# A change to a kernel

A Trainium2 kernel in raw Bass. Each change is traced through the code before it is run; then its result is given, and at the end why.

## The inputs

The reference program's inputs, by name, type and shape:

~~~text
x: float32 [128, 64, 128]
ctx_1024: float32 [128, 64, 128]
mask_BxS2_if1: int32 [128, 64]
mask_Bx1xSxS2_ik1: int32 [128, 1, 64, 64]
g_xattn: float32 [2]
g_ffn: float32 [2]
L0_xattn_Wq: float32 [128, 128]
L0_xattn_bq: float32 [128]
L0_xattn_Wk: float32 [128, 128]
L0_xattn_bk: float32 [128]
L0_xattn_Wv: float32 [128, 128]
L0_xattn_bv: float32 [128]
L0_xattn_Wo: float32 [128, 128]
L0_xattn_bo: float32 [128]
L0_ffn_gate_w: float32 [64, 128]
L0_ffn_gate_bias: float32 [64]
L0_ffn_eg_w: float32 [64, 64, 128]
L0_ffn_eu_w: float32 [64, 64, 128]
L0_ffn_ed_w: float32 [64, 128, 64]
L0_ffn_sg_w: float32 [128, 128]
L0_ffn_su_w: float32 [128, 128]
L0_ffn_sd_w: float32 [128, 128]
L1_xattn_Wq: float32 [128, 128]
L1_xattn_Wk: float32 [128, 128]
L1_xattn_Wv: float32 [128, 128]
L1_xattn_Wo: float32 [128, 128]
L1_xattn_bo: float32 [128]
L1_ffn_gate_w: float32 [8, 128]
L1_ffn_gate_up_proj: float32 [8, 1024, 128]
L1_ffn_down_proj: float32 [8, 128, 512]
~~~

## The kernel

This version passes the check below. Parts that the changes do not touch are left out, as marked.

~~~python
from contextlib import ExitStack
import numpy as np
import concourse.bass as bass
from concourse import mybir
F32 = mybir.dt.float32
F32R = mybir.dt.float32r
BF16 = mybir.dt.bfloat16
I32 = mybir.dt.int32
ACT = mybir.ActivationFunctionType
ALU = mybir.AluOpType
AX = mybir.AxisListType
P = 128
B, S, H = 128, 64, 128
HEADS, HD = 16, 8
HP = HEADS // 2
PAIRS = B * S // P
TILES = B * S // 512
NT = 4
# ... lines 19 to 27 left out
CHUNKS = WEIGHTED + 1
HBUFS = 3
# ... lines 30 to 32 left out
ROUTED = 8
DENSE = TILES - ROUTED
ROUTED_PAIRS = ROUTED * NT
# ... lines 36 to 50 left out
def need(eng, sem, value, before=0):
    if isinstance(value, int) and value <= 0:
        return
    eng.wait_ge(sem, value + before)
# ... lines 55 to 82 left out
def build(nc, A, rotary, out):
# ... lines 84 to 89 left out
    with stack:
# ... lines 91 to 94 left out
        x_res = sb("x_res", [P, PAIRS, H])
        stats = sb("stats", [P, PAIRS, 6])
        mean = sb("mean", [P, PAIRS])
        rstd = sb("rstd", [P, PAIRS])
# ... lines 99 to 106 left out
        tanh_g = sb("tanh_g", [P, 4])
# ... lines 108 to 122 left out
        down = sb("down", [P, CHUNKS, P])
        w_nat = down[:, 0:4, :]
        wo_nat = down[:, 4:6, :].rearrange("p h (c g d) -> p h c g d", c=2, g=HP)
        bias_row = down[0:1, 6:8, :]
        bias_perm = down[0:1, 8:12, :].rearrange("p (a q) h -> p a q h", a=2)
# ... lines 128 to 132 left out
        earlier = sb("earlier", [P, P], BF16)
# ... lines 134 to 159 left out
        x_norm = [area(H) for _ in range(2)]
# ... lines 161 to 178 left out
        gated = [area(512) for _ in range(2)]
        hidden = [area(512) for _ in range(HBUFS)]
        wide_weight = [stage[i][:].rearrange("p c h -> p (c h)") for i in range(WBUFS)]
        y_t = area(512)
        xm_norm = area(NT, H)
# ... lines 184 to 192 left out
        rt_gkeys = area(NT, 8)
        rt_keys = area(NT, 8)
        rt_sum = area(NT)
        rt_rsum = area(NT)
        place_all = area(ROUTED_PAIRS, E0)
        weight_all = area(ROUTED_PAIRS, E0)
        rows_so_far = area(E0)
        chosen_bf = area(NT * E0 // 2).bitcast(BF16)
        assert spot[0] <= 10480, spot
        xs_norm = sb("xs_norm", [P, ROUTED_PAIRS, H])
        keys = wqk[:, 0:2, :].rearrange("p a h -> p (a h)").rearrange("p (n k) -> p n k", k=8)
        row_of = wqk[:, 2:4, :].rearrange("p a h -> p (a h)").bitcast(I32).rearrange("p (n k) -> p n k", k=8)
        weight_of = cos_sin[:].rearrange("p a b s -> p (a b s)")[:, 0:ROUTED_PAIRS * TOP0]
# ... lines 206 to 211 stand in the diff
        in_blocks_t = y_t[0:E0, 160:224].bitcast(BF16)
        begun = y_t[0:E0, 224:352].bitcast(BF16)
        odd_expert = y_t[:, 0:ROW_BLOCKS].bitcast(I32)
        block_expert = y_t[0:1, 256:256 + ROW_BLOCKS].rearrange("p (n b) -> p n b", b=QUAD)
        pack = [y_t[0:1, 64 * i:64 * i + QUADS] for i in range(2)]
        at_row, in_block, in_quad, quad_row = [y_t[:, 64 * i:64 * i + 64].bitcast(I32)
                                               .rearrange("p (n k) -> p n k", k=8) for i in range(4)]
        q_in = [xs_norm[:, QUAD * i:QUAD * i + QUAD, :] for i in range(4)]
        q_y = [xs_norm[:, 16 + QUAD * i:16 + QUAD * i + QUAD, :] for i in range(4)]
        q_silu = [silu_g[i][:, 0:256].rearrange("p (b i) -> p b i", b=QUAD) for i in range(2)]
        q_hidden = [gated[i].rearrange("p (b t i) -> p b t i", b=QUAD, t=2) for i in range(2)]
        q_hidden_t = [hidden[i].rearrange("p (b s) -> p b s", b=QUAD) for i in range(2)]
        weight_t = sb("weight_t", [P, 256])
# ... lines 225 to 235 left out
        chosen = [area(PAIRS, E1) for _ in range(TOP1)]
# ... lines 237 to 260 left out
        ps_a, ps_b, ps_c, ps_d = ps
# ... lines 262 to 266 left out
        logits_ps, shared_gate_ps, shared_up_ps, shared_y_ps = ps_a, ps_b, ps_c, ps_d
# ... lines 268 to 270 left out
        norm_link = sem("norm_step")
        fill_done = sem("rows_filled")
        consts = sem("consts_built")
        const_dma = sem("constants_loaded")
        x_in = [sem(f"x_loaded{c}") for c in range(4)]
        bias_link = sem("bias_rotated")
        out_done = sem("out_stored")
        staged = [sem(f"weights_staged{i}") for i in range(STAGES)]
        tanh_done = sem("tanh_of_gates")
        names_attn = ["small_in", "w_turned", "wo_arranged", "bias_turned", "attn_ready",
                      "stats_done", "cleared",
                      "x_norm", "ctx0", "ctx1", "keep0", "keep1", "turned_in", "xc_t", "projected", "v_projected", "rot_terms",
                      "rot_sum", "q_halves", "k_rot", "k_blocks", "v_blocks", "masked", "qk", "row_max", "shifted", "exp",
                      "p_turned", "probs_t", "pv", "rsum", "heads_out", "heads_turned", "heads_t", "y", "x_mid",
                      "x_new"]
        names_moe = ["w_turned", "w_hi", "w_lo", "w_down", "router_in",
                     "sentinels", "stats_done",
# ... lines 288 to 294 stand in the diff
        sa = [{n: sem(f"a_{n}") for n in names_attn}]
        sa.append(dict(sa[0], stats_done=sem("a1_stats_done")))
        BEFORE = [dict.fromkeys(names_attn, 0), dict.fromkeys(names_attn, PAIRS)]
        BEFORE[1].update(small_in=160, w_turned=3, wo_arranged=2, attn_ready=1, cleared=10, q_halves=2 * PAIRS,
                         k_blocks=2 * PAIRS, v_blocks=2 * PAIRS, masked=2 * PAIRS, heads_out=2 * PAIRS,
                         ctx0=8 * PAIRS, ctx1=8 * PAIRS, keep0=16 * PAIRS, keep1=16 * PAIRS)
        names_sparse = ["w_turned", "w_hi", "w_lo", "w_down", "router_in", "stats_done",
                        "x_norm", "x_turned", "x_t", "logits", "exp", "rt", "rows",  "scattered0",
                        "scattered1", "block_in0", "block_in1", "b_turned", "x_hi", "x_lo", "gate_up", "silu",
                        "hidden", "h_turned", "h_t", "y", "y_kept", "y_out0", "y_out1", "y_in0", "y_in1", "mixed",
                        "x_new"]
        sm = [{n: sem(f"m{L}_{n}") for n in (names_moe, names_sparse)[L]} for L in range(2)]
        weights_dram = [nc.dram_tensor(f"token_weights{i}", [64, 512], F32).ap() for i in range(2)]
        rows_dram = nc.dram_tensor("expert_rows", [BLOCKS * P, H + 1], F32).ap()
# ... lines 309 to 312 left out
        def experts_done(eng):
            eng.wait_ge(sm[0]["x_new"], TILES)
# ... lines 315 to 333 left out
        def attn_stream(eng, L, s):
# ... lines 335 to 339 left out
            def step(p):
# ... lines 341 to 347 left out
                if L == 0:
                    eng.dma_start(fill[:, bass.ds(p.times(per_pair), per_pair), :],
                                  filler[:, 0:H].unsqueeze(1).to_broadcast([P, per_pair, H]))\
                       .then_inc(sm[0]["rows_filled"], 16)
# ... lines 352 to 359 left out
        def stage_jobs(L):
            jobs = []
            if L == 0:
                for kind, w, shared in (("gate", "eg_w", "sg_w"), ("up", "eu_w", "su_w"), ("down", "ed_w", "sd_w")):
                    full, sh = A[f"L0_ffn_{w}"], A[f"L0_ffn_{shared}"]
                    for j in range(8):
                        if kind == "down":
# ... lines 367 to 371 left out
            else:
                gup, dp = A["L1_ffn_gate_up_proj"], A["L1_ffn_down_proj"]
                for kind in ("gate", "up", "down"):
                    for e in range(8):
                        if kind == "down":
# ... lines 377 to 382 left out
        def split(L, kind):
            return kind != "down"
# ... lines 385 to 387 left out
        def moe_loads(eng, L, m):
# ... lines 389 to 395 left out
            for j, (src, n, kind, c) in enumerate(stage_jobs(L)):
# ... lines 397 to 399 left out
                if kind == "down" and L == 0 and n == 4:
                    dst = dst.rearrange("p c (e i) -> p (c e) i", e=2)
                elif n == 1 or (kind == "down" and L == 1):
                    dst = dst.rearrange("p c h -> p (c h)")
                eng.dma_start(dst, src).then_inc(staged[buf], 16)
        def sparse_sync(eng, m):
# ... lines 406 to 419 left out
            def finish(c):
                par = c.parity()
                if c.has():
                    need(eng, m["x_new"], c.n(-1))
# ... lines 424 to 426 left out
                if c.has(-2):
                    need(eng, m["x_new"], c.n(-1))
                    eng.dma_start(o_dram[:, bass.ds(c.times(2 * NT, -2), 2 * NT), :],
                                  x_res[:, bass.ds(c.times(2 * NT, -2), 2 * NT), :]).then_inc(out_done, 16)
# ... lines 431 to 435 left out
        def dense_sync(eng, m):
# ... lines 437 to 443 left out
            def spread_weight(t, c):
                g = (t - ROUTED) * WEIGHTED + c
                if g >= WBUFS:
                    t0, c0 = divmod(g - WBUFS, WEIGHTED)
                    need(eng, m["hidden"], chunks(ROUTED + t0, c0 + 1))
# ... lines 449 to 469 left out
            for first, last in SEGMENTS:
# ... lines 471 to 477 left out
                if last + 1 < TILES:
                    for c in range(WBUFS):
                        spread_weight(last + 1, c)
                    eng.wait_ge(m["sent"], 16 * ROUTED_PAIRS * TOP0)
                    run_quads(quad, QUADS + 5)
        @block.sync
        def _(sp):
            sp.dma_start(cos_sin[:], rotary).then_inc(const_dma, 16)
            attn_loads(sp, 0, sa[0])
            for c in range(4):
                sp.dma_start(x_res[:, 16 * c:16 * c + 16, :], x_dram[:, 16 * c:16 * c + 16, :]).then_inc(x_in[c], 16)
# ... lines 489 to 495 left out
        def attn_pool(eng, L, s):
# ... lines 497 to 510 left out
            def step(p):
                if p.has(-2):
                    need(eng, s["x_mid"], p.n(-1), had["x_mid"])
                    need(eng, s["k_blocks"], p.times(2, 2) if p.has(1) else 2 * PAIRS, had["k_blocks"])
                    row = x_res[:, bass.ds(p.n(-2), 1), :].squeeze(1)
                    g.tensor_tensor(row, row, bias_o[:], ALU.add).then_inc(s["x_new"], 1)
                if p.has(2):
# ... lines 518 to 525 left out
                        for half in range(2):
                            rows = slice(S * half, S * half + S)
                            g.tensor_tensor(q_halves[par][rows, :, half, :],
                                            rot_sum[rows, 0, :].rearrange("p (b s) -> p b s", b=2),
                                            bias_rot[rows, 0], ALU.add).then_inc(s["q_halves"], 1)
                        need(eng, s["q_halves"], p.times(2, 3), had["q_halves"])
                    need(eng, s["k_rot"], p.n(3), had["k_rot"])
                    need(eng, s["qk"], p.n(1), had["qk"])
                    need(eng, s["x_new"], p.n(-1), had["x_new"])
                    for b in range(2):
                        g.tensor_tensor(k_blocks[par][:, b],
                                        k_rot[par][:, S * b:S * b + S].unsqueeze(1).to_broadcast([P, HP, S]),
                                        half_mask[:].unsqueeze(2).to_broadcast([P, HP, S]), ALU.mult)\
                         .then_inc(s["k_blocks"], 1)
# ... lines 540 to 545 stand in the diff
            g.memset(rt_group, ABSENT).then_inc(m["sentinels"], 1)
# ... lines 547 to 552 stand in the diff
                    eng.wait_ge(m["rows"], n // QUARTER + 1)
                for k in range(TOP0):
                    eng.indirect_dma_start(sent_dram, bass.IndirectOffsetOnAxis(ap=row_of[:, n, k:k + 1], axis=0),
                                           xs_norm[:, n, :], None).then_inc(m["sent"], 16)
            for r in range(4):
                eng.wait_ge(m[f"q_out{r}"], 16 * QUADS // 4)
            for n in range(ROUTED_PAIRS):
                r = n % RINGS
                if n >= RINGS:
                    eng.wait_ge(m["mixed"], TOP0 * (n - RINGS + 1))
                for k in range(TOP0):
                    eng.indirect_dma_start(xs_norm[:, TOP0 * r + k, :], None, back_dram,
                                           bass.IndirectOffsetOnAxis(ap=row_of[:, n, k:k + 1], axis=0))\
                       .then_inc(m[f"back{r}"], 16)
# ... lines 567 to 668 left out
        def attn_pe(eng, L, s):
# ... lines 670 to 673 left out
            def step(p):
# ... lines 675 to 714 left out
                if p.has(3):
                    q = p.parity(3)
                    need(eng, s["x_norm"], p.n(4), had["x_norm"])
# ... lines 718 to 720 left out
                    t.transpose(ps_a[:, 0:P], x_norm[q], ident[:])
# ... lines 722 to 773 left out
        def dense_pe(eng, m):
# ... lines 775 to 780 left out
            def turn_x(t, dst):
                x = xs_norm[:, NT * t:NT * t + NT, :] if t < ROUTED else xm_norm
                for q in range(NT):
                    mm = t_.transpose(dst[:, P * q:P * q + P], x[:, q, :], ident[:])
                mm.then_inc(m["x_turned"], 1)
# ... lines 786 to 789 left out
                    for n, (a, b) in enumerate(((x_hi, router_hi), (x_lo, router_hi), (x_hi, router_lo))):
                        mm = t_.matmul(dst[:, E * q:E * q + E], a[t % 2][:, toks], b[:, 0:E],
                                       start=(n == 0), stop=(n == 2))
                mm.then_inc(m["logits"], 1)
            def turn_weights(t):
                need(eng, m["rt"], RT * (t + 1))
                for q in range(0, NT, 2):
                    mm = t_.transpose(misc_ps[:, E * q:E * q + P],
                                      rt_weight[:, q:q + 2, :].rearrange("p q e -> p (q e)"), ident[:])
                mm.then_inc(m["weights_turned"], 1)
            def shared(t):
                need(eng, m["silu"], t)
                need(eng, m["hidden"], t)
                three_passes(shared_gate_ps[:], gate_hi, gate_lo, WEIGHTED, t % 2)
# ... lines 804 to 810 stand in the diff
                mm.then_inc(m["down"], 1)
            def rank(t):
                need(eng, m["chosen"], t + 1)
                need(eng, m["placed"], 3 * (t - 1))
                ranks, counts = place_ps[t % 2][:, 0:NT * E], place_ps[t % 2][:, NT * E:NT * E + E]
                by_pair = chosen_bf.rearrange("p (q e) -> p q e", q=NT)
                t_.matmul(ranks, earlier[:], chosen_bf, start=True, stop=False, skip_group_check=True)
                for q in range(NT - 1):
                    t_.matmul(ranks[:, E * (q + 1):], all_ones[:],
                              by_pair[:, q:q + 1, :].to_broadcast([P, NT - 1 - q, E]), start=False, stop=(q == NT - 2),
                              skip_group_check=True)
                for q in range(NT):
                    mm = t_.matmul(counts, all_ones[:], by_pair[:, q, :], start=(q == 0), stop=(q == NT - 1),
                                   skip_group_check=True)
# ... lines 825 to 830 stand in the diff
                t_.matmul(misc_ps[:, P:P + E], in_blocks_t, earlier[0:E, 0:E], start=True, stop=True)
                t_.matmul(misc_ps[0:E, P + E:P + E + 1], earlier[0:E, 0:E], in_blocks_t[:, 0:1], start=True, stop=True)\
                  .then_inc(m["turned_tables"], 1)
                need(eng, m["tables"], 7)
                t_.matmul(misc_ps[:, 256:256 + ROW_BLOCKS], all_ones[0:E, :], begun, start=True, stop=True)\
                  .then_inc(m["turned_tables"], 1)
            def hook(t, c):
                if c == 2 and (t - 1 >= ROUTED) and t not in [first for first, _ in SEGMENTS]:
                    need(eng, m["y_kept"], t - ROUTED)
                    need(eng, m["weight_t"], t - ROUTED + 1)
                    turn_y()
                if t + 1 == TILES:
                    return
                if c == 6:
                    need(eng, m["x_norm"], t + 2)
                    need(eng, m["x_new"], t)
# ... lines 847 to 856 left out
            def gate_up(t, c):
# ... lines 858 to 860 left out
                need(eng, m["gated"], chunks(t, c - 2) - ROUTED)
                three_passes(gate_ps[c % 3], gate_hi, gate_lo, c, t % 2)
                three_passes(up_ps[c % 3], up_hi, up_lo, c, t % 2).then_inc(m["gate_up"], 1)
            def down_product(t, c):
                need(eng, m["hidden"], chunks(t, c + 1))
                if c == 0:
                    need(eng, m["y_kept"], t - ROUTED)
                t_.matmul(y_ps[:], down[:, c, :], hidden[c % HBUFS], start=(c == 0), stop=(c == C - 1))\
                  .then_inc(m["down"], 1)
# ... lines 870 to 886 left out
            def quad(j):
# ... lines 888 to 908 left out
                if j.has(-1):
                    need(eng, m["q_hidden_t"], j.n())
                    need(eng, m["q_y_kept"], j.n(-2))
                    for b in range(QUAD):
                        toks = slice(P * b, P * b + P)
                        mm = t_.matmul(q_y_ps[j.ring(2, -1)][:, toks], q_hidden_t[j.ring(2, -1)][:, b, :],
                                       down[:, bass.ds(packed[at - 1] // (2 * E ** b) % (E // 2), 1), :].squeeze(1),
# ... lines 916 to 924 left out
            eng.wait_ge(sa[0]["x_new"], PAIRS)
# ... lines 926 to 928 left out
            for t in range(ROUTED + 1):
                need(eng, m["x_norm"], t + 1)
                need(eng, m["x_lo"], t - 1)
                turn_x(t, turned_ps[t % 2])
                need(eng, m["squashed"], t)
                logits(t, logits_ps)
                if t > 0:
                    shared_down(t - 1)
                if t < ROUTED:
                    shared(t)
                if t > 0:
                    rank(t - 1)
            turn_tables()
            need(eng, m["tables"], 9)
# ... lines 943 to 949 stand in the diff
                    need(eng, m["silu"], chunks(last + 1))
                    need(eng, m["gated"], chunks(last + 1) - ROUTED)
                    eng.wait_ge(m["tables"], TABLES)
                    load_experts(0)
                    for j in range(2):
                        turn_quad(Step(0, j, QUADS, 4))
                need(eng, m["y_kept"], last - ROUTED + 1)
                need(eng, m["weight_t"], last - ROUTED + 2 if last + 1 < TILES else DENSE)
                turn_y()
                if last + 1 < TILES:
                    run_quads(quad, QUADS)
                    need(eng, m["q_y_kept"], QUADS)
                    need(eng, m["q_hidden_t"], QUADS)
        def sparse_pe(eng, m):
            t_ = nc.tensor
            def turn_and_route(t):
                par = t.parity()
                if t.has():
                    need(eng, m["x_norm"], t.n(1))
# ... lines 969 to 971 left out
                    mm.then_inc(m["x_turned"], 1)
# ... lines 973 to 998 left out
            def step(j):
# ... lines 1000 to 1003 left out
                if j.has(-2):
                    need(eng, m["hidden"], j.n(-1))
# ... lines 1006 to 1009 left out
                if j.has(-3):
                    need(eng, m["h_t"], j.n(-2))
                    need(eng, m["y_kept"], j.n(-3))
                    for c in range(4):
                        mm = t_.matmul(ps_b[:, 0:P], b_hidden_t[j.parity(-3)][:, P * c:P * c + P],
                                       down[:, bass.ds(first_down + c, 1), :].squeeze(1),
# ... lines 1016 to 1018 left out
                if j.has():
                    need(eng, m["x_lo"], j.n(1))
                    need(eng, m["silu"], j.n(-1))
                    need(eng, m["hidden"], j.n(-1))
# ... lines 1023 to 1073 left out
        def moe_act_setup(eng, L, m):
# ... lines 1075 to 1081 left out
            for j, (_, n, kind, c) in enumerate(stage_jobs(L)):
                eng.wait_ge(m["w_turned"], j + 2)
                dst = {"gate": gate_hi, "up": up_hi, "down": down}[kind]
                ins = a.copy(dst[:, c:c + n, :].rearrange("p c h -> p (c h)"), setup_ps[j % 4][:, 0:P * n])
                ins.then_inc(m["w_hi" if split(L, kind) else "w_down"], 1)
        def dense_act(eng, m):
            a = nc.scalar
            C, E = CHUNKS, EXPERTS[0]
            def keep_y(t):
                need(eng, m["down"], chunks(t, C))
                need(eng, m["y_turned"], t - ROUTED)
                a.copy(y_t, y_ps[:]).then_inc(m["y_kept"], 1)
            def split_x(t, src):
                need(eng, m["x_turned"], t + 1)
# ... lines 1096 to 1106 left out
            def slot(t, c, last):
# ... lines 1108 to 1112 left out
                if nxt:
                    u, k = nxt
                    need(eng, m["gate_up"], chunks(u, k + 1))
                    need(eng, m["gated"], chunks(u, k - 1) - ROUTED)
# ... lines 1117 to 1124 left out
            def split_quad(j):
                need(eng, m["q_turned"], j.n(1))
                need(eng, m["q_both"], j.n(-1))
                a.copy(x_hi[1 + j.ring(2)][:], q_turned_ps[j.ring(2)]).then_inc(m["q_hi"], 1)
            def quad(j):
                if j.has():
                    need(eng, m["q_both"], j.n(1))
                    need(eng, m["q_hidden"], j.n(-1))
                    a.activation(q_silu[j.ring(2)], q_both_ps[j.ring(2)].rearrange("p (b a i) -> p b a i", b=QUAD, a=2)
                                 [:, :, 0, :], ACT.Silu).then_inc(m["q_silu"], 1)
                if j.has(2):
                    split_quad(Step(j.i, j.off + 2, QUADS, 4))
                if j.has(-1):
                    r = j.ring(4, -1)
# ... lines 1139 to 1148 stand in the diff
                    a.activation(silu_g[t % 2], shared_gate_ps[:], ACT.Silu).then_inc(m["silu"], 1)
            keep_weights(ROUTED)
            need(eng, m["hidden"], ROUTED)
            for first, last in SEGMENTS:
                run_segment(slot, first, last)
                keep_y(last)
                if last + 1 < TILES:
                    need(eng, m["gated"], chunks(last + 1) - ROUTED)
                    for j in range(2):
                        split_quad(Step(0, j, QUADS, 4))
                    run_quads(quad, QUADS)
                    need(eng, m["q_hidden"], QUADS)
        def sparse_act(eng, m):
            a = nc.scalar
            std(eng, 3)
            def keep_x(t):
                par = t.parity()
                need(eng, m["x_turned"], t.n(1))
# ... lines 1167 to 1176 left out
            def step(j):
                keep_rows(Step(j.i, j.off + 1, BLOCKS))
                if j.has():
                    need(eng, m["gate_up"], j.n(1))
                    need(eng, m["hidden"], j.n(-1))
# ... lines 1182 to 1189 left out
        def _(act):
            for L in range(2):
                if L == 0:
                    act.wait_ge(sa[0]["small_in"], SMALL[0])
                    nc.scalar.activation(tanh_g[:], gates[:], ACT.Tanh).then_inc(tanh_done, 1)
# ... lines 1195 to 1198 left out
        def layer_norm_scales(eng, s, k):
# ... lines 1200 to 1202 left out
            v.tensor_tensor(ln_tmp[:, 0, :], me, mo, ALU.subtract).then_inc(norm_link, 1)
            v.tensor_tensor(ln_tmp[:, 1, :], qe, qo, ALU.add).then_inc(norm_link, 1)
            v.tensor_tensor(mean[:], me, mo, ALU.add).then_inc(norm_link, 1)
            eng.wait_ge(norm_link, 7 * k + 3)
            v.scalar_tensor_tensor(ln_tmp[:, 2, :], ln_tmp[:, 0, :], 0.25, ln_tmp[:, 0, :], ALU.mult, ALU.mult)\
             .then_inc(norm_link, 1)
            v.tensor_scalar(mean[:], mean[:], 0.5, None, ALU.mult).then_inc(norm_link, 1)
            v.tensor_scalar(ln_tmp[:, 1, :], ln_tmp[:, 1, :], 1.0 / H, EPS, ALU.mult, ALU.add)\
             .then_inc(norm_link, 1)
            eng.wait_ge(norm_link, 7 * k + 6)
            v.tensor_tensor(ln_tmp[:, 2, :], ln_tmp[:, 2, :], ln_tmp[:, 1, :], ALU.add).then_inc(var_done, 1)
            eng.wait_ge(std_done, k + 1)
            v.reciprocal(rstd[:], ln_tmp[:, 0, :]).then_inc(norm_link, 1)
            eng.wait_ge(norm_link, 7 * k + 7)
        def attn_dve_setup(eng, L, s):
# ... lines 1218 to 1228 left out
            if L == 0:
# ... lines 1230 to 1236 left out
                for ab in range(2):
                    for half in range(2):
                        dst = bias_perm[:, ab].rearrange("p q (h r j) -> p q h r j", h=HEADS, r=2)
                        for q in range(2):
                            ins = v.tensor_copy(dst[:, q, :, half, :], rows[:, q, :, (half + ab) % 2, :])
                        ins.then_inc(s["bias_turned"], 1)
# ... lines 1243 to 1247 left out
            for b in range(2):
                rows = slice(S * b, S * b + S)
                v.tensor_scalar(wo[rows, b].rearrange("p a b -> p (a b)"), ps_b[rows, 0:2 * P],
                                tanh_g[rows, L:L + 1], None, ALU.mult)
            last = v.tensor_scalar(bias_o[:], bias_o[:], tanh_g[:, L:L + 1], None, ALU.mult)
# ... lines 1253 to 1268 left out
        def moe_dve_setup(eng, L, m):
            v = nc.vector
            if L == 0:
# ... lines 1272 to 1274 left out
                v.tensor_tensor(router_lo[:], misc_ps[:, 0:E], router_hi[:].bitcast(F32), ALU.subtract)\
                 .then_inc(m["w_lo"], 1)
            split_weights(eng, L, m)
        def split_weights(eng, L, m):
            v = nc.vector
            n_lo = 0
            for j, (_, n, kind, c) in enumerate(stage_jobs(L)):
# ... lines 1282 to 1286 left out
                v.tensor_tensor(lo[:, c:c + n, :].rearrange("p c h -> p (c h)"), setup_ps[j % 4][:, 0:P * n],
                                hi[:, c:c + n, :].bitcast(F32).rearrange("p c h -> p (c h)"), ALU.subtract)\
                 .then_inc(m["w_lo"], 1)
        def attn_dve(eng, L, s):
# ... lines 1291 to 1294 left out
            def step(p):
# ... lines 1296 to 1300 left out
                if p.has(4):
                    need(eng, s["turned_in"], p.n(3), had["turned_in"])
                    v.tensor_scalar(x_norm[par], x_res[:, bass.ds(p.n(4), 1), :].squeeze(1),
                                    mean[:, bass.ds(p.n(4), 1)], rstd[:, bass.ds(p.n(4), 1)],
                                    ALU.subtract, ALU.mult).then_inc(s["x_norm"], 1)
                if p.has():
                    need(eng, s["row_max"], p.n(1), had["row_max"])
                    need(eng, s["p_turned"], p.n(-1), had["p_turned"])
                    v.tensor_tensor(scores[par].rearrange("p g b k -> p b g k"),
                                    ps_s[:].rearrange("p (b g k) -> p b g k", b=2, g=HP),
                                    row_max[par].rearrange("p (b g) -> p b g", b=2).unsqueeze(3)
                                    .to_broadcast([P, 2, HP, S]), ALU.subtract)\
                     .then_inc(s["shifted"], 1)
                if p.has(-2):
                    need(eng, s["y"], p.n(-1), had["y"])
                    row = x_res[:, bass.ds(p.n(-2), 1), :].squeeze(1)
                    v.tensor_tensor(row, ps_d[:, P:2 * P], row, ALU.add).then_inc(s["x_mid"], 1)
                if p.has(-3):
                    need(eng, s["x_new"], p.n(-2), had["x_new"])
                    v.bn_stats(stats[:, bass.ds(p.n(-3), 1), :].squeeze(1),
                               x_res[:, bass.ds(p.n(-3), 1), :].squeeze(1)).then_inc(m["stats_done"], 1)
                if p.has(1):
# ... lines 1323 to 1325 left out
                    for b in range(2):
                        rows = slice(S * b, S * b + S)
                        if L == 0:
                            ins = v.scalar_tensor_tensor(masked[q][rows, b, :], keep_in[q][rows, :], 0.0,
                                                         future[rows, b, :], ALU.is_equal, ALU.max)
                        else:
                            ins = v.tensor_scalar(masked[q][rows, b, :], keep_in[q][rows, :], 0.0, None, ALU.is_equal)
                        ins.then_inc(s["masked"], 1)
# ... lines 1334 to 1339 left out
                if p.has(1):
# ... lines 1341 to 1343 left out
                    for b in range(2):
# ... lines 1345 to 1347 left out
                        if L == 0:
                            ins = v.tensor_tensor(dst, src, bias_v[rows, :]
                                                  .rearrange("p (h g d) -> p g h d", g=HP, h=2),
                                                  ALU.add)
                        else:
                            ins = v.tensor_copy(dst, src)
                        ins.then_inc(s["v_blocks"], 1)
# ... lines 1355 to 1375 left out
        def dense_dve(eng, m):
# ... lines 1377 to 1410 left out
            STAGES_RT = len(route_stages(rt_weight))
            FIRST_WEIGHT = STAGES_RT - 5
            done = [0]
            for x in route_stages(rt_weight):
                done.append(done[-1] + len(x))
            assert done[-1] == RT, done
            def route(t, k):
                weight = weight_all[:, NT * t:NT * t + NT, :] if t < ROUTED else rt_weight[:, :, 0:E]
                need(eng, m["rt"], RT * t + done[k])
                if k == 0:
                    need(eng, m["squashed"], t + 1)
                if k == FIRST_WEIGHT:
                    need(eng, m["weights_turned"], t - ROUTED)
# ... lines 1424 to 1433 stand in the diff
                need(eng, m["x_hi"], t + 1)
                v.tensor_tensor(x_lo[t % 2][:], src, x_hi[t % 2][:].bitcast(F32), ALU.subtract)\
                 .then_inc(m["x_lo"], 1)
            def choose(t):
                need(eng, m["rt"], RT * t + done[FIRST_WEIGHT])
                need(eng, m["ranked"], t)
                v.tensor_scalar(chosen_bf.rearrange("p (q e) -> p q e", q=NT), rt_marked[:, :, 0:E], TAKEN, None,
                                ALU.is_equal).then_inc(m["chosen"], 1)
            def place(t):
                ranks = place_ps[t % 2][:, 0:NT * E].rearrange("p (q e) -> p q e", q=NT)
                need(eng, m["ranked"], t + 1)
                need(eng, m["placed"], 3 * t)
                v.tensor_tensor(place_tmp, ranks, rows_so_far.unsqueeze(1).to_broadcast([P, NT, E]), ALU.add)\
                 .then_inc(m["placed"], 1)
                need(eng, m["placed"], 3 * t + 1)
                v.scalar_tensor_tensor(place_all[:, NT * t:NT * t + NT, :], chosen_bf.rearrange("p (q e) -> p q e", q=NT),
                                       CHOSEN, place_tmp, ALU.mult, ALU.add).then_inc(m["placed"], 1)
                v.tensor_tensor(rows_so_far, rows_so_far, place_ps[t % 2][:, NT * E:NT * E + E], ALU.add)\
                 .then_inc(m["placed"], 1)
            def shared_hidden(t):
                need(eng, m["silu"], t + 1)
# ... lines 1455 to 1465 stand in the diff
                eng.wait_ge(m["tables"], 1)
                v.tensor_scalar(whole, padded, 7, None, ALU.arith_shift_right).then_inc(m["tables"], 1)
                eng.wait_ge(m["tables"], 2)
                v.tensor_copy(in_blocks, whole).then_inc(m["tables"], 1)
            def keep_counts():
                eng.wait_ge(m["turned_tables"], 1)
                v.tensor_copy(in_blocks_t, misc_ps[0:E, 0:P]).then_inc(m["tables"], 1)
            def find_first():
                eng.wait_ge(m["turned_tables"], 2)
                v.tensor_scalar(first_row, misc_ps[:, P:P + E], float(P), None, ALU.mult).then_inc(m["tables"], 1)
                v.tensor_copy(first_col, misc_ps[0:E, P + E:P + E + 1]).then_inc(m["tables"], 1)
                eng.wait_ge(m["tables"], 6)
                v.tensor_scalar(begun, number[0:E, :], first_col, None, ALU.is_ge).then_inc(m["tables"], 1)
            def find_experts():
                count = misc_ps[:, 256:256 + ROW_BLOCKS]
                eng.wait_ge(m["turned_tables"], 3)
                v.tensor_scalar(odd_expert, count, 1.0, None, ALU.add).then_inc(m["tables"], 1)
                v.tensor_scalar(block_expert.rearrange("p n b -> p (n b)"), count[0:1], -1.0, None, ALU.add)\
                 .then_inc(m["tables"], 1)
                eng.wait_ge(m["tables"], 9)
                v.tensor_scalar(odd_expert, odd_expert, 1, None, ALU.bitwise_and).then_inc(m["tables"], 1)
                eng.wait_ge(m["tables"], 10)
                v.tensor_scalar(odd_half, odd_expert, upper[:, 0:1], None, ALU.is_equal).then_inc(m["tables"], 1)
                eng.wait_ge(m["tables"], 11)
                v.scalar_tensor_tensor(pack[0], block_expert[:, :, 1], float(E), block_expert[:, :, 0],
                                       ALU.mult, ALU.add).then_inc(m["tables"], 1)
                eng.wait_ge(m["tables"], 12)
                v.scalar_tensor_tensor(pack[1], block_expert[:, :, 2], float(E ** 2), pack[0], ALU.mult, ALU.add)\
                 .then_inc(m["tables"], 1)
                eng.wait_ge(m["tables"], 13)
                v.scalar_tensor_tensor(block_experts[0:1, 0:QUADS], block_expert[:, :, 3], float(E ** 3), pack[1],
                                       ALU.mult, ALU.add).then_inc(m["tables"], 1)
            LINKS = QUARTER + 6
            def find_rows(i, part):
                pairs = slice(QUARTER * i, QUARTER * i + QUARTER)
                before = TABLES + LINKS * i
                def link(ins):
                    ins.then_inc(m["tables"], 1)
                if part == 0:
                    eng.wait_ge(m["tables"], before)
                    link(v.tensor_tensor(place_all[:, pairs, :], place_all[:, pairs, :],
                                         first_row.unsqueeze(1).to_broadcast([P, QUARTER, E]), ALU.add))
                elif part < 3:
                    eng.wait_ge(m["tables"], before + 1)
# ... lines 1510 to 1512 left out
                else:
                    eng.wait_ge(m["tables"], before + QUARTER + 1)
                    link(v.tensor_scalar(at_row, keys[:, pairs, :], -1.0 - CHOSEN, None, ALU.add))
                    eng.wait_ge(m["tables"], before + QUARTER + 2)
# ... lines 1517 to 1519 left out
                    eng.wait_ge(m["tables"], before + QUARTER + 4)
                    link(v.tensor_tensor(in_block, in_block, in_quad, ALU.bitwise_or))
                    eng.wait_ge(m["tables"], before + QUARTER + 6)
                    v.tensor_tensor(row_of[:, pairs, :], in_block, quad_row, ALU.bitwise_or).then_inc(m["rows"], 1)
            def find_weight(i):
                n, k = divmod(i, TOP0)
                if i == 0:
                    eng.wait_ge(m["rows"], QUARTERS)
                    eng.wait_ge(m["tables"], TABLES + LINKS * QUARTERS)
                    eng.wait_ge(m["rt"], RT * ROUTED)
                need(eng, m["weights"], i - 1)
                v.scalar_tensor_tensor(unread[i % 2], place_all[:, n, :], keys[:, n, k:k + 1], weight_all[:, n, :],
                                       ALU.is_equal, ALU.mult, accum_out=weight_of[:, i:i + 1]).then_inc(m["weights"], 1)
            def mix(i):
                n, k = divmod(i, TOP0)
                r = n % RINGS
                if i == 0:
                    eng.wait_ge(m["weights"], ROUTED_PAIRS * TOP0 + 1)
# ... lines 1538 to 1540 left out
                v.scalar_tensor_tensor(x_res[:, n, :], xs_norm[:, TOP0 * r + k, :], weight_of[:, i:i + 1], x_res[:, n, :],
                                       ALU.mult, ALU.add).then_inc(m["mixed"], 1)
                if k == TOP0 - 1:
                    eng.wait_ge(m["mixed"], i + 1)
                    v.bn_stats(stats[:, n, :], x_res[:, n, :]).then_inc(sa[1]["stats_done"], 1)
            def x_out(t):
                need(eng, m["y_turned"], t - ROUTED + 1)
                rows = x_res[:, NT * t:NT * t + NT, :]
                v.scalar_tensor_tensor(rows, misc_ps[:].rearrange("p (q h) -> p q h", q=NT), tanh_g[:, 2:3],
                                       rows, ALU.mult, ALU.add).then_inc(m["x_new"], 1)
            def x_stats(t):
                need(eng, m["x_new"], t + 1)
                for n in range(NT * t, NT * t + NT):
                    v.bn_stats(stats[:, n, :], x_res[:, n, :]).then_inc(sa[1]["stats_done"], 1)
            SENDING, MIXING = SEGMENTS[0][0], SEGMENTS[1][0]
            def hook(c, t, first_of_segment):
# ... lines 1557 to 1575 left out
                if c == 4:
                    normalise(t + 1)
# ... lines 1578 to 1582 left out
            def gate_times_up(t, c):
# ... lines 1584 to 1586 left out
                need(eng, m["hidden"], chunks(t, c - 1))
                v.tensor_tensor(gated[k], up_ps[c % 3], silu_g[k], ALU.mult).then_inc(m["gated"], 1)
            def times_weight(t, c):
                need(eng, m["gated"], chunks(t, c + 1) - ROUTED)
                need(eng, m["down"], chunks(t, c + 1 - HBUFS))
                k = (t * C + c) % 2
                if c >= WEIGHTED:
                    v.tensor_copy(hidden[c % HBUFS], gated[k]).then_inc(m["hidden"], 1)
# ... lines 1595 to 1597 left out
                v.tensor_tensor(hidden[c % HBUFS], gated[k], wide_weight[g % WBUFS], ALU.mult)\
                 .then_inc(m["hidden"], 1)
# ... lines 1600 to 1608 left out
            def split_quad(j):
                need(eng, m["q_hi"], j.n(1))
                v.tensor_tensor(x_lo[1 + j.ring(2)][:], q_turned_ps[j.ring(2)], x_hi[1 + j.ring(2)][:].bitcast(F32),
                                ALU.subtract).then_inc(m["q_lo"], 1)
            def quad(j):
                if not j.has():
                    return
                need(eng, m["q_silu"], j.n(1))
                need(eng, m["q_hidden_turned"], j.n(-1))
                twice = [P, QUAD, 2, INTER0]
                up = q_both_ps[j.ring(2)].rearrange("p (b a i) -> p b a i", b=QUAD, a=2)[:, :, 1, :]
                v.tensor_tensor(q_hidden[j.ring(2)], up.unsqueeze(2).to_broadcast(twice),
                                q_silu[j.ring(2)].unsqueeze(2).to_broadcast(twice), ALU.mult).then_inc(m["q_hidden"], 1)
                if j.has(2):
                    split_quad(Step(j.i, j.off + 2, QUADS, 4))
                need(eng, m["q_hidden_turned"], j.n(1))
                need(eng, m["q_y"], j.n(-1))
# ... lines 1626 to 1636 stand in the diff
                    place(t - 1)
                if t == ROUTED:
                    count_blocks()
                for k in range(STAGES_RT):
                    route(t, k)
                    if t + 1 <= ROUTED and k == 3:
                        split_x(t + 1, turned_ps[(t + 1) % 2])
                    if t == ROUTED:
                        for at, step in ((3, keep_counts), (5, find_first), (8, find_experts)):
                            if k == at:
# ... lines 1647 to 1655 stand in the diff
                    eng.wait_ge(m["weights"], ROUTED_PAIRS * TOP0)
                    v.tensor_scalar(weight_of, weight_of, tanh_g[:, 2:3], None, ALU.mult).then_inc(m["weights"], 1)
                    eng.wait_ge(m["down"], chunks(last + 1))
                    for j in range(2):
                        split_quad(Step(0, j, QUADS, 4))
                x_out(last)
                x_stats(last)
                if last + 1 < TILES:
                    run_quads(quad, QUADS)
                    need(eng, m["q_y"], QUADS)
        def sparse_dve(eng, m):
            v = nc.vector
            layer_norm_scales(eng, m, 3)
            wide = [P, PAIRS, E1]
            def normalise(t):
                par = t.parity()
                need(eng, m["x_turned"], t.n(-1))
                for q in range(NT):
                    n = t.times(NT, plus=q)
                    ins = v.tensor_scalar(d_x[par][:, q, :], x_res[:, bass.ds(n, 1), :].squeeze(1),
                                          mean[:, bass.ds(n, 1)], rstd[:, bass.ds(n, 1)], ALU.subtract, ALU.mult)
                ins.then_inc(m["x_norm"], 1)
            run_steps(eng, normalise, 0, 2, TILES - 3, TILES - 1, TILES)
            done = [0]
            def count(ins):
                done[0] += 1
                return ins.then_inc(m["rt"], 1)
# ... lines 1683 to 1692 left out
            count(v.tensor_tensor(prob, logits, over_experts(best), ALU.subtract))
# ... lines 1694 to 1700 left out
            for k in range(TOP1):
# ... lines 1702 to 1710 left out
                count(v.tensor_tensor(chosen[k], over_tokens(descend[:]), over_experts(best), ALU.is_equal))
                all_done()
                if k == 0:
                    count(v.scalar_tensor_tensor(others, chosen[0], -2.0, prob, ALU.mult, ALU.add))
                    all_done()
            count(v.tensor_tensor(picked.rearrange("p (n e) -> p n e", e=E1), chosen[0], chosen[1], ALU.add))
# ... lines 1717 to 1721 left out
            for k in range(TOP1):
                count(v.scalar_tensor_tensor(share[:, k, :], top[k], tanh_g[:, 3:4], total, ALU.mult, ALU.mult))
# ... lines 1724 to 1762 left out
            count(v.tensor_tensor(first, ends, held, ALU.subtract))
# ... lines 1764 to 1766 left out
            count(v.tensor_tensor(place, src, ps_b[:].rearrange("p (n e) -> p n e", e=E1), ALU.subtract))
# ... lines 1768 to 1780 left out
            for k in range(TOP1):
                count(v.tensor_tensor((key, others)[k], chosen[k], place, ALU.mult))
# ... lines 1783 to 1792 left out
            def fill_rows(rows, slot, pair):
                v.tensor_scalar(rows[:, :, 0:H], x_res[:, bass.ds(pair, 1), :].to_broadcast([P, TOP1, H]),
                                mean[:, bass.ds(pair, 1)], rstd[:, bass.ds(pair, 1)], ALU.subtract, ALU.mult)
# ... lines 1796 to 1803 left out
            def late_rows(j):
# ... lines 1805 to 1807 left out
                v.tensor_scalar(row_out[par][0][:, 0, 0:H], x_res[:, bass.ds(pair, 1), :].squeeze(1),
                                mean[:, bass.ds(pair, 1)], rstd[:, bass.ds(pair, 1)], ALU.subtract, ALU.mult)
                v.tensor_copy(row_out[par][0][:, 0, H:H + 1].bitcast(I32), targets[:, bass.ds(pair, 1), par])
                v.tensor_copy(slot_now[par][0][:, 0:1], slots[:, bass.ds(pair, 1), par]).then_inc(m["rows"], 1)
            def split_rows(j):
                if j.has():
# ... lines 1814 to 1817 left out
                    v.tensor_tensor(x_lo[par][:, 0:P], ps_c[:, 0:P], x_hi[par][:, 0:P].bitcast(F32), ALU.subtract)\
                     .then_inc(m["x_lo"], 1)
            def step(j):
# ... lines 1821 to 1828 left out
                if j.has():
                    need(eng, m["silu"], j.n(1))
                    need(eng, m["h_turned"], j.n(-1))
                    v.tensor_tensor(b_hidden[par], up_ps[par], b_silu[par], ALU.mult).then_inc(m["hidden"], 1)
# ... lines 1833 to 1839 left out
            def mix(c):
                par = c.parity()
                need(eng, m[f"y_in{par}"], c.of_parity(16 * TOP1))
                for k in range(TOP1):
                    if k == 1:
                        need(eng, m["mixed"], c.n(1))
                    for q in range(2 * NT):
                        n = c.times(2 * NT, plus=q)
                        row = x_res[:, bass.ds(n, 1), :].squeeze(1)
                        ins = v.scalar_tensor_tensor(row, y_in[par][:, k, q, :],
                                                     share[:, k, :][:, bass.ds(n, 1)], row, ALU.mult, ALU.add)
                    ins.then_inc(m["mixed" if k == 0 else "x_new"], 1)
            run_steps(eng, mix, 0, 2, TILES // 2 - 3, TILES // 2 - 1, TILES // 2)
        def input_stats(dve):
            for c in range(4):
                dve.wait_ge(x_in[c], 16)
                for n in range(16 * c, 16 * c + 16):
                    nc.vector.bn_stats(stats[:, n, :], x_res[:, n, :]).then_inc(sa[0]["stats_done"], 1)
# ... lines 1858 to 1893 left out
~~~

## The check

Each version is built for the chip and then run in the instruction-level simulator with its race detector on. The run must end, and the outputs must be finite and agree with the reference within bounds. A version can fail by a data race, a semaphore race, a deadlock, NaN or inf, wrong values, a read of memory that it has not written, or a refusal by the build. The simulator fills memory that was never written with NaN and refuses most reads of bytes that still belong to an earlier tile. The race detector takes semaphore waits and drains, with what follows from them, as order. Queue order serves between TensorE's matmuls and transposes, except in the row-tile case below; on another engine it does not order a compute instruction's write after an earlier compute instruction's read, whatever the distance. It also counts as data races, when nothing orders them, two engines on one PSUM bank and 32-partition quadrant, reads included; two matmuls from different row tiles of one tiling mode into one bank and quadrant; and two Pool instructions in which different Q7 cores both read or both write the same 16 partitions, the cores being counted from each operand's start partition. A wait on an engine's compute instruction covers its earlier compute instructions. Most reads of SBUF or PSUM bytes last written under another tensor's name are refused, padding included.

## Change 1, to the kernel above

~~~diff
--- before.py
+++ after.py
@@ -206,6 +206,7 @@
         odd_half = bias_rot[:].rearrange("p a b s -> p (a b s)")
         first_row, first_col = bias_v[:, 0:E0], bias_v[0:E0, E0:E0 + 1]
         unread = [bias_o[:, E0 * i:E0 * i + E0] for i in range(2)]
+        shared_scaled = [gated[1], hidden[2]]
         place_tmp = gated[0][:, 0:NT * E0].rearrange("p (q e) -> p q e", q=NT)
         padded, whole = y_t[:, 0:E0].bitcast(I32), y_t[:, E0:2 * E0].bitcast(I32)
         in_blocks = y_t[:, 128:160].bitcast(BF16)
@@ -288,7 +289,7 @@
                      "x_norm", "x_turned", "x_hi", "x_lo", "logits", "squashed", "rt", "weights_turned", "weight_t",
                      "w_stored", "wide0", "wide1", "wide2",
                      "gate_up", "silu", "gated", "hidden", "down", "y_kept", "y_turned", "x_new",
-                     "chosen", "ranked", "placed", "tables", "turned_tables", "rows_filled", "rows", "sent", "weights",
+                     "chosen", "ranked", "scaled", "placed", "tables", "turned_tables", "rows_filled", "rows", "sent", "weights",
                      "q_in0", "q_in1", "q_in2", "q_in3", "q_turned", "q_hi", "q_lo", "q_both", "q_silu", "q_hidden",
                      "q_hidden_turned", "q_hidden_t", "q_y", "q_y_kept", "q_out0", "q_out1", "q_out2", "q_out3",
                      "back0", "back1", "back2", "back3", "back4", "mixed"]
@@ -540,6 +541,10 @@
             run_steps(eng, step, -2, 4, 59, PAIRS + 1, PAIRS)
         def dense_pool(eng, m):
             g = nc.gpsimd
+            def add_shared(t):
+                need(eng, m["scaled"], t + 1)
+                rows = x_res[:, NT * t:NT * t + NT, :].rearrange("p q h -> p (q h)")
+                g.tensor_tensor(rows, rows, shared_scaled[t % 2], ALU.add).then_inc(m["x_new"], 1)
             eng.wait_ge(sa[0]["x_new"], PAIRS)
             eng.wait_ge(sa[0]["heads_t"], PAIRS)
             g.memset(rt_masked, ABSENT).then_inc(m["sentinels"], 1)
@@ -547,6 +552,16 @@
             g.memset(rt_keys, ABSENT).then_inc(m["sentinels"], 1)
             g.memset(rt_gkeys, ABSENT).then_inc(m["sentinels"], 1)
             g.memset(rows_so_far, 1.0).then_inc(m["sentinels"], 1)
+            eng.wait_ge(norm_link, 14)
+            for t in range(ROUTED + 1):
+                for q in range(NT):
+                    n = NT * t + q
+                    ins = g.tensor_scalar(xs_norm[:, n, :] if t < ROUTED else xm_norm[:, q, :], x_res[:, n, :],
+                                          mean[:, n:n + 1], rstd[:, n:n + 1], ALU.subtract, ALU.mult)
+                ins.then_inc(m["x_norm"], 1)
+                if t >= 2:
+                    add_shared(t - 2)
+            add_shared(ROUTED - 1)
             eng.wait_ge(m["rows_filled"], 16 * PAIRS)
             for n in range(ROUTED_PAIRS):
                 if n % QUARTER == 0:
@@ -804,7 +819,7 @@
                 three_passes(shared_up_ps[:], up_hi, up_lo, WEIGHTED, t % 2).then_inc(m["gate_up"], 1)
             def shared_down(t):
                 need(eng, m["hidden"], t + 1)
-                need(eng, m["x_new"], t)
+                need(eng, m["scaled"], t)
                 for q in range(NT):
                     mm = t_.matmul(shared_y_ps[:, P * q:P * q + P], hidden[t % 2][:, P * q:P * q + P],
                                    down[:, WEIGHTED, :], start=True, stop=True)
@@ -825,6 +840,7 @@
                 mm.then_inc(m["ranked"], 1)
             def turn_tables():
                 need(eng, m["tables"], 3)
+                need(eng, m["scaled"], ROUTED)
                 t_.matmul(misc_ps[0:E, 0:P], in_blocks[0:1, :], all_ones[0:1, :], start=True, stop=True)\
                   .then_inc(m["turned_tables"], 1)
                 need(eng, m["tables"], 4)
@@ -943,7 +959,7 @@
             turn_weights(ROUTED)
             eng.wait_ge(m["squashed"], ROUTED + 1)
             eng.wait_ge(m["placed"], 3 * ROUTED)
-            eng.wait_ge(m["x_new"], ROUTED)
+            eng.wait_ge(m["scaled"], ROUTED)
             for first, last in SEGMENTS:
                 run_segment(slot, first, last)
                 if last + 1 < TILES:
@@ -1139,10 +1155,16 @@
                     need(eng, m["q_y"], j.n())
                     need(eng, m[f"q_out{r}"], j.of_ring(16, 4, -5))
                     a.copy(q_y[r].rearrange("p b h -> p (b h)"), q_y_ps[j.ring(2, -1)][:]).then_inc(m["q_y_kept"], 1)
+            def scale_shared(t):
+                need(eng, m["down"], t + 1)
+                need(eng, m["x_new"], t - 1)
+                a.mul(shared_scaled[t % 2], shared_y_ps[:], tanh_g[:, 2:3]).then_inc(m["scaled"], 1)
             std(eng, 1)
             for t in range(ROUTED + 1):
                 split_x(t, turned_ps[t % 2])
                 squash(t, logits_ps)
+                if t > 0:
+                    scale_shared(t - 1)
                 if t < ROUTED:
                     need(eng, m["gate_up"], t + 1)
                     need(eng, m["hidden"], t - 1)
@@ -1424,10 +1446,10 @@
                 for f in route_stages(weight)[k]:
                     f().then_inc(m["rt"], 1)
             def normalise(t):
-                need(eng, m["x_turned"], t if t > ROUTED else 0)
+                need(eng, m["x_turned"], t)
                 for q in range(NT):
                     n = NT * t + q
-                    ins = v.tensor_scalar(xs_norm[:, n, :] if t < ROUTED else xm_norm[:, q, :], x_res[:, n, :],
+                    ins = v.tensor_scalar(xm_norm[:, q, :], x_res[:, n, :],
                                           mean[:, n:n + 1], rstd[:, n:n + 1], ALU.subtract, ALU.mult)
                 ins.then_inc(m["x_norm"], 1)
             def split_x(t, src):
@@ -1455,11 +1477,6 @@
                 need(eng, m["gate_up"], t + 1)
                 need(eng, m["down"], t - 1)
                 v.tensor_tensor(hidden[t % 2], shared_up_ps[:], silu_g[t % 2], ALU.mult).then_inc(m["hidden"], 1)
-            def shared_out(t):
-                need(eng, m["down"], t + 1)
-                rows = x_res[:, NT * t:NT * t + NT, :]
-                v.scalar_tensor_tensor(rows, shared_y_ps[:].rearrange("p (q h) -> p q h", q=NT), tanh_g[:, 2:3],
-                                       rows, ALU.mult, ALU.add).then_inc(m["x_new"], 1)
             def count_blocks():
                 eng.wait_ge(m["placed"], 3 * ROUTED)
                 v.tensor_scalar(padded, rows_so_far, P - 2.0, None, ALU.add).then_inc(m["tables"], 1)
@@ -1626,11 +1643,8 @@
                 half = odd_half[:, bass.ds(j.times(QUAD), QUAD)].unsqueeze(2).to_broadcast([P, QUAD, P])
                 v.tensor_tensor(q_hidden_t[j.ring(2)], q_hidden_ps[:].rearrange("p (b s) -> p b s", b=QUAD), half,
                                 ALU.mult).then_inc(m["q_hidden_t"], 1)
-            normalise(0)
             split_x(0, turned_ps[0])
             for t in range(ROUTED + 1):
-                if t + 1 <= ROUTED:
-                    normalise(t + 1)
                 if t < ROUTED:
                     shared_hidden(t)
                 if t > 0:
@@ -1647,9 +1661,8 @@
                                 step()
                     if t < ROUTED and k == FIRST_WEIGHT - 1:
                         choose(t)
-                if t < ROUTED:
-                    shared_out(t)
             eng.wait_ge(m["down"], ROUTED)
+            eng.wait_ge(m["x_new"], ROUTED)
             for first, last in SEGMENTS:
                 run_segment(slot, first, last)
                 if last + 1 < TILES:
~~~

### Trace

1. The hunks, in order.
- `shared_scaled = [gated[1], hidden[2]]`: two [P, 512] views of existing areas.
- A new semaphore, `m["scaled"]`.
- Pool: `add_shared`, and a loop over t = 0..8 that writes `xs_norm`/`xm_norm`, increments `x_norm` and adds into `x_res`.
- PE: `shared_down` waits on `scaled` in place of `x_new`. `turn_tables` gains `scaled` >= 8. The wait before the segments moves to `scaled` >= 8.
- ACT: `scale_shared` reads `shared_y_ps` (`ps_d`) and writes `shared_scaled`.
- DVE: `normalise` keeps only `xm_norm`. `shared_out`, `normalise(0)` and the loop's normalise calls go. `x_new` >= 8 is added before the segments.

2. Operands and space. `a.mul` takes PSUM [P, 512] fp32, writes SBUF [P, 512] and scales by the [P, 1] operand `tanh_g[:, 2:3]`. The Trainium skill's ScalarE page allows a per-partition scale and PSUM input. Both Pool forms have only SBUF operands, all from partition 0, so each Q7 core keeps its own 16 partitions. `rows` flattens four adjacent x_res rows to 512, which matches. No bytes are allocated. The printed name lists hold 37, 61 and 33 semaphores, with one more for `a1_stats_done`; the link semaphores, the staging ones and `scaled` come on top of these.

3. Are `gated[1]` and `hidden[2]` free in the routed phase? `shared_hidden` writes `hidden[t % 2]`, slots 0 and 1 only. `place_tmp` is `gated[0]`. The tables lie in `y_t`, `bias_rot`, `bias_v`, `bias_o`, `wqk`, `cos_sin` and areas of their own. The first ACT write waits for `down` >= 1, which comes from PE after `eng.wait_ge(sa[0]["x_new"], PAIRS)`, so the attention areas are dead by then.

4. Reuse of the two slots. t = 0 writes `gated[1]` and t = 1 writes `hidden[2]`. t = 2 waits for `x_new` >= 1, which is `add_shared(0)`, the last reader of `gated[1]`. t = 7 waits for `x_new` >= 6, which is `add_shared(5)`, the reader of `hidden[2]`. After t = 7, DVE's first segment writes to `gated` and `hidden` follow its wait for `x_new` >= 8, covering both last Pool reads.

5. Does Pool see finished `mean` and `rstd`? `layer_norm_scales` makes three increments, then three, then the reciprocal: seven per k, with the final wait at 7k + 7. ACT calls `std(eng, 1)`, so the dense call is k = 1 and its reciprocal brings 14. The call itself is left out. The DVE bn_stats reads of x_res come before that point, so Pool's later writes to x_res are ordered after them. The k = 2 overwrite of `mean` follows `x_new` >= 8.

6. Pool reads x_res rows in normalise(t) and writes them in add_shared(t), and the queue alone does not order that pair. For t = 0, add_shared(0) waits for `scaled` >= 1. ACT gave it after `down` >= 1. PE gave that after `turn_x(0)`, behind `x_norm` >= 1, the increment on Pool's normalise(0). The same chain holds at t = 4 and t = 7. The earlier Pool writes of x_res were waited for at `sa[0]["x_new"]` PAIRS.

7. Deadlock, walked by hand.
- Trip 0: Pool gives `x_norm` 1, PE turns x, ACT and DVE split it, and logits, shared(0), silu and hidden follow.
- Trip 1: Pool has already given `x_norm` 2. PE's shared_down(0) needs `hidden` 1 and gives `down` 1. ACT scale_shared(0) gives `scaled` 1.
- Trip 2: PE's shared_down(1) needs `scaled` 1. Pool, after normalise(2), runs add_shared(0) on `scaled` 1. ACT's scale_shared(1) needs `x_new` 0.
- Trip 5: ACT's scale_shared(4) needs `x_new` 3, which is add_shared(2) in Pool's trip 4, and that needs only `scaled` 3 from ACT's trip 3.
- Trip 8: PE's shared_down(7) needs `scaled` 7 and `hidden` 8. Pool's normalise(8) precedes add_shared(6), so PE gets `x_norm` 9. ACT then gives `scaled` 8 and add_shared(7) gives `x_new` 8.
Every wait looks backwards, so no cycle forms. The waits inside `squash` are left out and unchanged.

8. Two engines now increment `x_new` and `x_norm`. DVE's first x_out comes after its wait for `x_new` >= 8. DVE's normalise(9) waits for `x_turned` >= 9, which is `turn_x(8)` behind `x_norm` 9. The same wait orders its overwrite of `xm_norm` after PE's reads. Increments are therefore ordered.

9. PE's old wait on `x_new` came from DVE; which DVE reads did it cover? Turned banks have `x_lo` >= t - 1. `ps_b` and `ps_c` have `silu` and `hidden`. Place banks have `placed`. Before the segments, `eng.wait_ge(m["placed"], 3 * ROUTED)` ends place(7), issued in DVE's trip 8 after split_x(8), and `need(eng, m["tables"], 9)` ends DVE's later reads of `misc_ps`, so all of DVE's routed PSUM reads are covered. ACT's last read of `ps_d` as `shared_y_ps` is covered by `scaled` >= 8 there, and in `turn_tables` should `misc_ps` share that bank.

10. Which DVE work did `x_norm` >= 1 cover? normalise(0) on DVE stood behind the weight split, whose `w_lo` subtractions read `setup_ps`. Pool gives the same order: its `norm_link` >= 14 is a DVE increment issued after the weight split. The PE lines just before the loop (926 to 928) are left out. ACT's `w_down` copies also read `setup_ps`; whether `w_lo` is among PE's own weight waits is not printed. The `lo` weights themselves are covered: logits and shared follow DVE's `x_lo`, issued after setup.

11. DVE's own hazards without shared_out. choose(t) rewrites `chosen_bf` after place(t-1) read it. Its wait for `rt` at `RT * t + done[FIRST_WEIGHT]` is met by DVE instructions issued after that place, which orders it. shared_hidden(t) keeps its `down` t - 1 wait.

12. Later readers. The scatter from `xs_norm` waits for `rows`, which DVE gives inside the segments, after `x_new` >= 8 and so after all of Pool's normalises. mix and its bn_stats read x_res rows 0 to 31 behind the same wait. `tanh_g`, written by ACT itself, reaches scale_shared by way of DVE work done after `tanh_done` and the attention chain.

13. Values. The product with tanh comes first, then the fp32 add: the same formula with one more rounding at most.

14. Weighing. No fault appears in the printed lines. The riskiest new access is ACT's rewrite of `shared_scaled[t % 2]` under Pool's read, closed by `need(eng, m["x_new"], t - 1)`. Step 10's weight waits on PE are unseen. The forecast is a pass.

Verdict before the run: it passes the check (chance of passing: 77 in 100).

### Result

The version passed the check. It also gave the right result on a Trainium2 chip.

## Why change 1 passed

A near version failed with a data race:

~~~text
PsumBankConflict: PSUM bank conflict (core 0): PE WRITE(ps_d) and the earlier Activation READ(ps_d) both use PSUM bank 7, partitions 0-31, and nothing orders them: the earlier instruction is Activation instruction #321 and engine PE is only synchronized with Activation instructions through #319.
Prior Instruction I-17596 : ACT Activation wait:S[m0_x_new]>=6 out=[dt.float32@arena_set+3072:[[10480, 128], [1, 512]]] in=[dt.float32@ps_d_set:[[512, 128], [1, 512]], 0, dt.float32@tanh_g_set+2:[[4, 128], [1, 1]], 0] func=ActivationFunctionType.Identity  update:S[m0_scaled]++1
[cut]
~~~

From that version to this one:

~~~diff
--- before.py
+++ after.py
@@ -841,4 +841,5 @@
             def turn_tables():
                 need(eng, m["tables"], 3)
+                need(eng, m["scaled"], ROUTED)
                 t_.matmul(misc_ps[0:E, 0:P], in_blocks[0:1, :], all_ones[0:1, :], start=True, stop=True)\
                   .then_inc(m["turned_tables"], 1)
~~~

The weakest place is `ps_d` after the last shared product. `shared_y_ps` is `ps_d`, and the last routed trip ends with `scale_shared(7)` on ACT reading it while PE goes on to `turn_tables`. Before the change, `shared_out` read that bank on DVE. PE's `need(eng, m["tables"], 3)` then covered it, because DVE gives `tables` after `shared_out(7)`. With the read moved to ACT, `tables` says nothing about it: DVE's table work does not wait for `scaled` or `x_new`.

The added `need(eng, m["scaled"], ROUTED)` waits for `scaled` >= 8, the increment on that very read.

The near version lacks only this line. Its message names a PE write to `ps_d`, bank 7, against Activation #321, which waits for `m0_x_new` >= 6 and increments `m0_scaled`: that is `scale_shared(7)`, since t - 1 = 6. PE was synchronized only through #319, likely the `x_hi` copy of `split_x(8)`, reached through DVE. The later `eng.wait_ge(m["scaled"], ROUTED)` comes too late. The deciding rule is in the PSUM page and the check: two engines may not touch one bank and quadrant unordered. With the added wait the two accesses are ordered; this version also gave the right result on the chip. The near version on a chip: not run.

The trace in hindsight. The forecast was right. Step 9 decided it: it lists ACT's last read of `ps_d` as covered by `scaled` >= 8 in `turn_tables` "should misc_ps share that bank". The message confirms the PE write to `ps_d`, settling that condition. It did not say that `tables` had covered the read only while DVE made it, and step 14 ranked the rewrite of `shared_scaled` as riskiest instead. Step 5 rests on a left-out `layer_norm_scales` call, and so does the order in step 10. The recounts hold: 37, 61 and 33 names, `norm_link` 14, and `x_new` >= 1 and >= 6 for slots of t = 2 and t = 7.

To carry over. When a PSUM read moves from one engine to another, recheck every later write to that bank, above all those protected only by an unrelated semaphore of the old reader's engine, and find a wait that covers the new reader's last instruction.
